# A change to a kernel

A Trainium2 kernel in raw Bass. Each change is traced through the code before it is run; then its result is given, and at the end why.

## The inputs

From the reference program:

~~~python
kernel_name = 'mk_recurrent_d2_jaxref_r8_87fb24'
~~~

The reference program's inputs, by name, type and shape:

~~~text
L0_attn_x: float32 [4, 256, 256]
L0_attn_Wq: float32 [256, 512]
L0_attn_Wk: float32 [256, 128]
L0_attn_Wv: float32 [256, 128]
L0_attn_Wo: float32 [512, 256]
L0_attn_lambda_q1: float32 [16]
L0_attn_lambda_k1: float32 [16]
L0_attn_lambda_q2: float32 [16]
L0_attn_lambda_k2: float32 [16]
L0_attn_gn_w: float32 [512]
L0_attn_gn_b: float32 [512]
L0_ffn_gate_w: float32 [16, 256]
L0_ffn_w1: float32 [16, 176, 256]
L0_ffn_w2: float32 [16, 256, 176]
L0_ffn_w3: float32 [16, 176, 256]
L0_ffn_sw1: float32 [352, 256]
L0_ffn_sw2: float32 [256, 352]
L0_ffn_sw3: float32 [352, 256]
L1_attn_Wqkv: float32 [768, 256]
L1_attn_bqkv: float32 [768]
L1_attn_Wo: float32 [256, 256]
L1_attn_bo: float32 [256]
L1_ffn_gate_weight: float32 [8, 256]
L1_ffn_w1: float32 [8, 256, 256]
L1_ffn_w2: float32 [8, 256, 256]
~~~

## The kernel

This version passes the check below. Parts that the changes do not touch are left out, as marked.

~~~python
from contextlib import ExitStack
import concourse.bass as bass
from concourse import mybir
import numpy as np
P = 128
ALU = mybir.AluOpType
ACT = mybir.ActivationFunctionType
F32 = mybir.dt.float32
I32 = mybir.dt.int32
U32 = mybir.dt.uint32
BF16 = mybir.dt.bfloat16
AX_X = mybir.AxisListType.X
BATCH, SEQ, D = 4, 256, 256
TILES = BATCH * SEQ // P
HALVES = SEQ // P
KD = D // P
DH = 16
# ... lines 18 to 20 left out
PARTS = 3
STACK = 6 * DH
DEEP = STACK + PARTS
SCALE = DH ** -0.5
E0, SHARED, F0 = 16, 2, 176
EXPERTS0 = E0 + SHARED
FH = F0 // 2
TOP = 2
TOKENS = BATCH * SEQ
SLOT_TILES0 = (TOP * TOKENS + E0 * (P - 1)) // P
# ... lines 31 to 43 stand in the diff
QUAD = 32
QUADS = P // QUAD
UNITS_MAX = 8
ROPE_COLS = HALVES * 2 * DH
# ... lines 48 to 72 left out
        at = C_ROPE + layer * ROPE_COLS
# ... lines 74 to 93 left out
        self.banks, self.full, self.free, self.order, self.at = banks, full, free, [], {}
    def plan(self, key, engine):
        ordinal = 1 + sum(e == engine for e, _ in self.order)
        self.at[key] = len(self.order)
        self.order.append((engine, ordinal))
    def bank(self, key):
        return self.banks[self.at[key] % len(self.banks)]
    def wait_free(self, pe, key):
        before = self.at[key] - len(self.banks)
        if before >= 0:
            engine, ordinal = self.order[before]
            pe.wait_ge(self.free[engine], ordinal)
    def wait_full(self, eng, key):
        eng.wait_ge(self.full, self.at[key] + 1)
    def emptied(self, key):
        engine, ordinal = self.order[self.at[key]]
        return self.free[engine], ordinal
    def wait_drained(self, pe, keys=None):
# ... lines 112 to 115 left out
def program(nc, x_d, consts_d, wqkv0_d, wo0_d, lam_d, gn_d, gate0_d, w13_d, w2_d,
            wqkv1_d, bqkv_d, wo1_d, bo_d, gate1_d, f1a_d, f1b_d, out_d, x0_slots_d, y0_slots_d, x1_slots_d, y1_slots_d):
    with ExitStack() as ctx:
        def sb(name, shape, dt=F32):
            return ctx.enter_context(nc.sbuf_tensor(name, shape, dt))
        def sem(name):
            return ctx.enter_context(nc.semaphore(name))
        banks = [ctx.enter_context(nc.psum_tensor(f"bank{i}", [P, 512], F32)) for i in range(8)]
        class Arena:
            def __init__(self, name, words):
                self.t, self.words, self.at = sb(name, [P, words]), words, 0
            def piece(self, shape, dt=F32):
                n = int(np.prod(shape))
                words = n if dt == F32 else (n + 1) // 2
                assert self.at + words <= self.words, (self.at, words, self.words)
                v = self.t[:, self.at:self.at + words]
                self.at += words
                if dt != F32:
                    v = v.bitcast(dt)
                if len(shape) > 1:
                    names = "abcdef"[:len(shape)]
                    v = v.rearrange(f"p ({' '.join(names)}) -> p {' '.join(names)}", **dict(zip(names, shape)))
                return v
            def restart(self):
                self.at = 0
# ... lines 141 to 146 left out
        ones = sb("ones", [P, P], BF16)
        head_mean = cst[:, C_HEAD:C_HEAD + P]
        odd, even = cst[:, C_ODD:C_ODD + 1], cst[:, C_ODD + 1:C_ODD + 2]
        xnT = sb("xnT", [P, KD, TILES, P])
        xres = sb("xres", [P, TILES, D])
        wqkv = sb("wqkv", [P, KD, 3 * D])
# ... lines 153 to 158 left out
        bqkv, bo = shared[:, 0:3 * D], shared[:, 3 * D:4 * D]
# ... lines 160 to 166 left out
        moe = Arena("moe", EXPERTS0 * KD * (2 * F0 + D))
        w13 = moe.piece([EXPERTS0, KD, 2 * F0])
        w2 = moe.piece([EXPERTS0, 2, D])
        moe.restart()
        f1a = moe.piece([E1, KD, F1])
# ... lines 172 to 184 stand in the diff
        masks = work.piece([C_TABLES - C_KEPT])
        sc0 = wo[:, 0:3, :].rearrange("p c d -> p (c d)").rearrange("p (k n) -> p k n", k=6)
        zeros = wo[:, 3, :]
# ... lines 188 to 203 stand in the diff
        nmax = work.piece([32])
        nmax_r = work.piece([32])
        nparts = work.piece([2, PARTS * 32], BF16)
        nT = work.piece([2, P], BF16)
        work.restart()
        xs = work.piece([4, D])
# ... lines 210 to 219 left out
        ld = {n: sem("ld_" + n) for n in ("tables", "cst", "wqkv", "wo", "gate", "lam", "gn", "bias", "w13", "w2",
# ... lines 221 to 259 left out
        def attention_state(n, maps, kgroups, vheads, vwidth, kof):
# ... lines 261 to 269 left out
            a.st = Ring(banks[4:6], sem(p + "st_full"), act=sem(p + "st_free"))
            a.po = Ring(banks[7:8], sem(p + "po_full"), act=sem(p + "po_free_act"))
            a.valued = sem(p + "valued")
            a.sums_free = sem(p + "sums_free")
            a.onorm = sem(p + "onorm")
            a.stacked = sem(p + "stacked")
            a.nmax = sem(p + "nmax")
            a.rows = [sem(p + "rows0"), sem(p + "rows1")]
            a.ones = sem(p + "ones")
            a.cut = sem(p + "cut")
# ... lines 280 to 350 stand in the diff
                    a.pj.plan((kind, w), "dve")
                elif kind == "out":
                    a.pj.plan(("o", w), "act" if n == 0 else "dve")
# ... lines 354 to 361 stand in the diff
                    a.po.plan(("o", w[0], w[1] // 2), "act")
            return a
        attns = [attention_state(0, 32, 8, 4, 32, lambda m: m // 4),
                 attention_state(1, 16, 16, 16, 16, lambda m: m)]
        def rope_tables(a, half):
# ... lines 367 to 372 left out
            return a.tail[at:at + 1] if at >= 0 else []
        def back_at(n, lag):
            return [t for t in range(TILES) if max(SLOT_TILES0 + 7 + t, SLOT_TILES0 + 4 + 2 * t) + lag == n]
# ... lines 376 to 382 stand in the diff
        def pick_of(a, j):
            at = C_PICK + QUAD * (UNITS_MAX if a.n == 1 and j == 0 else j)
            return cst[:, at:at + QUAD]
        sums = banks[6][:, 0:SEQ]
# ... lines 387 to 418 left out
        def _(sp):
# ... lines 420 to 424 left out
            sp.dma_start(gate[:, :, :], gate0_d).then_inc(ld["gate"], 16)
            sp.dma_start(gate1[:, :, :], gate1_d).then_inc(ld["gate"], 16)
            sp.dma_start(wqkv[:, :, :], wqkv0_d).then_inc(ld["wqkv"], 16)
            sp.dma_start(lamv[:, :, :], lam_d.partition_broadcast(P)).then_inc(ld["lam"], 16)
            sp.dma_start(gn[:, :, :], gn_d).then_inc(ld["gn"], 16)
            sp.dma_start(tables, consts_d[:, C_TABLES:]).then_inc(ld["tables"], 16)
            sp.wait_ge(zeroed, 1)
            for j in range(SLOT_TILES0):
                sp.dma_start(x0_slots_d[j * P:j * P + P, :], zeros).then_inc(filled, 16)
            for j in range(SLOT_TILES1):
# ... lines 435 to 442 stand in the diff
            def maximum_rows(a, tiles):
# ... lines 444 to 456 stand in the diff
            for n in range(SLOT_TILES0 + 5):
                if n < SLOT_TILES0:
                    if n >= 4:
                        m0.xt.wait_full(sp, n - 4)
                    sp.dma_start(xs[:, n % 4, :], x0_slots_d[n * P:n * P + P, :]).then_inc(xs_loaded[n % 4], 16)
                if n >= 5:
                    j = n - 5
                    sp.wait_ge(*m0.dn.emptied(j))
                    sp.dma_start(y0_slots_d[j * P:j * P + P, :], ys[:, j % 4, :]).then_inc(ys_stored[j % 4], 16)
            sp.wait_ge(*a0.pj.emptied(("o", TILES - 1)))
            sp.dma_start(wqkv[:, :, :], wqkv1_d).then_inc(ld["wqkv1"], 16)
            sp.dma_start(wo[:, 0:2, :], wo1_d).then_inc(ld["wo1"], 16)
            sp.dma_start(bqkv, bqkv_d.partition_broadcast(P)).then_inc(ld["bias"], 16)
            sp.dma_start(bo, bo_d.partition_broadcast(P)).then_inc(ld["bias"], 16)
# ... lines 471 to 480 stand in the diff
                    row = e * CAPACITY + at
                    sp.dma_start(y1_slots_d[row:row + n, :], ys1[0:n, e % 2, c, :]).then_inc(ys1_stored[e % 2], 16)
            for i in range(TILES):
# ... lines 484 to 487 left out
        def _(pe):
            def layer_norm(q, xn_t):
                for g in range(TILES // 2):
                    q.tp.wait_free(pe, g)
                    bank = q.tp.bank(g)
                    for u in range(2):
                        i = 2 * g + u
                        pe.wait_ge(q.xn, i + 1)
                        for k in range(KD):
                            mm = nc.tensor.transpose(bank[:, (2 * u + k) * P:(2 * u + k + 1) * P],
                                                     xn_t[:, i, k * P:(k + 1) * P], ident)
                    mm.then_inc(q.tp.full, 1)
            def logits(a):
                pe.wait_ge(ld["gate"], 32)
                norms[a.n].tp.wait_drained(pe)
                key = ("logits", a.n)
                a.pj.wait_free(pe, key)
                experts, weights = ((E0, gate), (E1, gate1))[a.n]
                for i in range(TILES):
                    for k in range(KD):
# ... lines 508 to 523 stand in the diff
                a.pj.wait_free(pe, key)
                for u in range(8):
                    mm = nc.tensor.transpose(bfv(a.pj.bank(key))[0:STACK, u, :],
# ... lines 527 to 537 stand in the diff
                a.s.wait_free(pe, (b, q))
                bank = a.s.bank((b, q))
                n = P * (half + 1)
                view = bank[:, :].rearrange("p (m s) -> p m s", s=n)
                nc.tensor.matmul(view[:, :, half * P:half * P + P], identb[:, :],
# ... lines 543 to 577 stand in the diff
                a.pj.wait_free(pe, key)
                n = PARTS * a.maps
                nc.tensor.transpose(bfv(a.pj.bank(key))[0:n, 0, :], nparts[:, i % 2, 0:n], identb[:, :])\
                    .then_inc(a.pj.full, 1)
            def value(a, b, j):
# ... lines 583 to 589 left out
                probs = [pT[a.st.at[(b, j, u)] % 6] for u in range(3)]
                o0 = c * SEQ if a.n == 0 else 0
                first = a.n == 0 or c == 0
                for keys in range(2):
                    t0 = keys * P
                    moving = [probs[2][:, r * P:r * P + P] if keys else probs[r // 2][:, (r % 2) * SEQ:(r % 2) * SEQ + SEQ]
                              for r in range(QUADS)]
                    for r in range(QUADS):
                        q = QUAD * r
                        mm = nc.tensor.matmul(a.po.bank(key)[q:q + QUAD, o0 + t0:o0 + SEQ], value_columns(a, b, keys, j, r),
# ... lines 600 to 613 left out
                nc.tensor.matmul(a.pj.bank(key)[:, 0:4], head_mean, gn_mv[:, :, 0] if kind == "mean" else gn_vin,
                                 start=True, stop=True).then_inc(a.pj.full, 1)
            def out(a, i):
# ... lines 617 to 621 left out
                for c in range(a.pairs):
                    mm = nc.tensor.matmul(a.pj.bank(key)[:, 0:D], zT[:, c, half * P:half * P + P], wo[:, c, :],
                                          start=(c == 0), stop=(c == a.pairs - 1))
                mm.then_inc(a.pj.full, 1)
            def ranks(a):
# ... lines 627 to 630 left out
                for i in range(TILES + 1):
                    for j in range(min(i + 1, TILES)):
                        mm = nc.tensor.matmul(a.pj.bank(key)[:, i * experts:(i + 1) * experts],
                                              (triu if j == i else ones)[:, :], hot[:, j * experts:(j + 1) * experts],
                                              start=(j == 0), stop=(j == min(i, TILES - 1)))
                mm.then_inc(a.pj.full, 1)
            def down(e):
                for c, (at, n) in enumerate(DN1):
                    m1.dn.wait_free(pe, (e, c))
                    for f in range(2):
                        mm = nc.tensor.matmul(m1.dn.bank((e, c))[0:n, 0:D], gelT[:, e, f, at:at + n],
                                              f1b[:, e, f, :], start=(f == 0), stop=(f == 1))
                        if f == 1:
                            mm.then_inc(m1.dn.full, 1)
# ... lines 645 to 651 stand in the diff
                        scores(a, *w)
                    elif kind == "exp":
                        exp_scores(a, *w)
                    elif kind == "rows":
                        rows(a, w)
# ... lines 657 to 761 left out
        def _(act):
            def copy(dst, src):
                return nc.scalar.activation(dst, src, ACT.Copy)
            def layer_norm(q):
                for g in range(TILES // 2):
                    q.tp.wait_full(act, g)
                    copy(xnT[:, :, 2 * g:2 * g + 2, :].rearrange("p k u t -> p u k t"),
                         q.tp.bank(g)[:, :].rearrange("p (u k t) -> p u k t", u=2, k=KD)).then_inc(q.tp.free["act"], 1)
            def attention(a, steps):
                for kind, w in steps:
                    if kind == "choose":
                        act.wait_ge(norms[a.n].expin, 1)
                        sc = (sc0, sc1)[a.n]
                        nc.scalar.activation(sc[:, 1, :], sc[:, 0, :], ACT.Exp).then_inc(norms[a.n].expd, 1)
# ... lines 776 to 787 stand in the diff
                        if w >= 2:
                            for p in range(2):
                                done = [i for i in range(w - 1) if (i // HALVES) % 2 == p]
                                if done:
                                    act.wait_ge(a.rows[p], 16 * PARTS * len(done))
                        a.pj.wait_full(act, ("rows", w))
# ... lines 794 to 807 stand in the diff
                        if b >= 1:
                            act.wait_ge(a.onorm, a.pairs * (b - 1) + p + 1)
                        a.po.wait_full(act, key)
                        copy(raw_of(a, p), a.po.bank(key)[:, 0:a.wide]).then_inc(a.po.free["act"], 1)
                        if p == a.pairs - 1:
                            if b >= 1:
                                act.wait_ge(a.onorm, a.pairs * b)
                            act.wait_ge(a.valued, a.units * (b + 1))
                            copy(inverse, sums).then_inc(a.sums_free, 1)
                    elif kind == "z":
                        act.wait_ge(a.scaled, w + 1)
                        for c in range(a.pairs):
                            last = nc.scalar.activation(zT[:, c, :], zT[:, c, :], ACT.Identity,
                                                        scale=gn_scale[:, c:c + 1], bias=gn_bias[:, c:c + 1])
# ... lines 822 to 876 left out
        def _(pool):
            nc.gpsimd.memset(zeros, 0.0).then_inc(zeroed, 1)
            nc.gpsimd.memset(ones[:, :], 1.0).then_inc(s_ones, 1)
            nc.gpsimd.memset(minus_half, -0.5).then_inc(s_ones, 1)
            pool.wait_ge(s_ones, 2)
            zero_fill = pool.to_reg(0.0)
            def power(ready, n, done, count, dst, src, width):
                pool.wait_ge(ready, n)
                nc.gpsimd.tensor_tensor(dst, src, minus_half[:, 0:width], ALU.pow).then_inc(done, 1)
                pool.wait_ge(done, count)
            def ones_beside(a):
                if a.n == 1:
# ... lines 889 to 909 stand in the diff
                    elif kind == "send":
                        send(x1_slots_d, slot1_in[:, w:w + 1], xn1[:, w, :], sent1)
                    elif kind == "ranks":
                        pool.wait_ge(filled, 16 * (SLOT_TILES0 + SLOT_TILES1))
                        pool.wait_ge(norms[a.n].routed, 1)
            def send(slots_d, slot, src, done):
# ... lines 916 to 940 left out
        def _(dve):
            chain = [0]
            def link(ins):
                chain[0] += 1
                ins.then_inc(dve_c, 1)
                dve.wait_ge(dve_c, chain[0])
# ... lines 947 to 972 left out
            def logits(a):
# ... lines 974 to 985 left out
            def first_largest(v, over, experts, src, dst):
                link(nc.vector.tensor_reduce(r8a, src, AX_X, ALU.max))
                link(nc.vector.tensor_tensor(dst, src, over(r8a), ALU.is_ge))
                count = iota[:, 0:experts].unsqueeze(1).to_broadcast([P, TILES, experts])
# ... lines 990 to 999 stand in the diff
                    h = DH // 2
                    nc.vector.tensor_tensor(rot_b[:, g0:g1, 0:h], src[:, :, h:DH],
# ... lines 1002 to 1053 stand in the diff
                n = P * (half + 1)
                nc.vector.tensor_reduce(nmax[:, ms[0]:ms[-1] + 1], a.s.bank((b, q))[:, :].rearrange("p (m s) -> p m s", s=n),
                                        AX_X, ALU.max, negate=True).then_inc(a.s.free["dve"], 1)
                last = a.units - 1 if half == 0 else 3 * a.units - 1
                if q != last:
# ... lines 1059 to 1061 left out
                dve.wait_ge(*a.s.emptied((b, q)))
                if i >= 2:
                    a.pj.wait_full(dve, ("rows", i - 2))
                parts = nparts[:, i % 2, 0:PARTS * m].rearrange("p (k m) -> p k m", m=m)
# ... lines 1066 to 1070 left out
            def recip(a, b):
# ... lines 1072 to 1104 left out
                nc.vector.tensor_copy(gn_mean, a.pj.bank(("mean", b))[:, 0:4]).then_inc(a.pj.free["dve"], 1)
# ... lines 1106 to 1111 left out
                nc.vector.tensor_scalar(gn_ve, a.pj.bank(("variance", b))[:, 0:4], EPS, None, ALU.add)\
# ... lines 1113 to 1176 left out
            def slots1(a):
# ... lines 1178 to 1196 left out
                nc.vector.tensor_tensor(slot1_in[:, :], r8a, kept, ALU.add).then_inc(norms[1].routed, 1)
            def rows_out(e):
                for c, (at, n) in enumerate(DN1):
# ... lines 1200 to 1202 left out
                    nc.vector.tensor_copy(ys1[0:n, e % 2, c, :], m1.dn.bank((e, c))[0:n, 0:D]).then_inc(m1.dn.free["dve"], 1)
            def attention(a, steps):
                for kind, w in steps:
# ... lines 1206 to 1212 stand in the diff
                        recip(a, w)
                    elif kind == "norm":
                        norm(a, *w)
                    elif kind == "logits":
                        logits(a)
# ... lines 1218 to 1316 left out
    def kt(a, parts=P):
# ... lines 1318 to 1326 left out
    w1, w3, w2 = f("L0_ffn_w1"), f("L0_ffn_w3"), f("L0_ffn_w2")
    up = np.concatenate([w1, w3], axis=1)
    down = w2.transpose(0, 2, 1)
# ... lines 1330 to 1333 left out
    down = np.concatenate([down, sdown]).reshape(EXPERTS0, 2, FH, D).transpose(2, 0, 1, 3)
# ... lines 1335 to 1356 left out
    slots = [nc.dram_tensor(n, (rows, D), F32, kind="Internal").ap()
             for n, rows in (("x0_slots", SLOT_TILES0 * P), ("y0_slots", SLOT_TILES0 * P),
                             ("x1_slots", SLOTS1 + TOKENS), ("y1_slots", SLOTS1))]
# ... lines 1360 to 1362 left out
~~~

## The check

Each version is built for the chip and then run in the instruction-level simulator with its race detector on. The run must end, and the outputs must be finite and agree with the reference within bounds. A version can fail by a data race, a semaphore race, a deadlock, NaN or inf, wrong values, a read of memory that it has not written, or a refusal by the build. The simulator fills memory that was never written with NaN and refuses most reads of bytes that still belong to an earlier tile.

## Change 1, to the kernel above

~~~diff
--- before.py
+++ after.py
@@ -31,13 +31,16 @@
 E1, F1 = 8, 256
 CAPACITY = 160
 SCHEDULE = (
-    dict(maxima=(2, 1, 1, 3, 4, 4, 4, 5), project1=0, project1_at=2, rotate1=0, rotate1_at=2,
-         parts1=(2, 2, 2, 3, 3), rows0=0, rows1=(8, 0), recip=0, norm=(0, 1, 2, 3), mean=3, variance=4,
-         scale=5, out0=6, out1=7, project0=4, rotate0=4, parts0=(8, 8, 8, 8, 8),
-         choose=(0, 4), ranks=(0, 5), send=(1, 0, 1)),
-    dict(maxima=(2, 1, 6, 3), project1=0, project1_at=0, rotate1=0, rotate1_at=0, parts1=(1, 1, 1, 1), rows0=0,
-         rows1=(4, 2), recip=0, norm=(0, 1), out0=2, out1=3, project0=2, rotate0=2,
-         parts0=(4, 4, 4, 4), choose=(1, 0), ranks=(1, 3), send=(2, 0, 2)),
+    dict(project=((0, 1), (0, 2)), rotate=((0, 2), (0, 3)), split=(1, 1), stack=(1, 1),
+         parts=((2, 1), (2, 2), (2, 3), (3, 1), (3, 2)), next_tile=4, rows=((3, 1), (8, 1)),
+         recip=(1, 1), norm=((2, 2), (3, 2), (4, 2), (5, 2)), mean=(6, 1), variance=(6, 3), scale=(7, 2),
+         out=((7, 3), (8, 1)), logits=(0, 3), choose=(1, 3), ranks=(3, 3),
+         send=tuple((16 + i, 3) for i in range(8)), down=()),
+    dict(project=((0, 1), (0, 2)), rotate=((0, 2), (0, 3)), split=(0, 3), stack=(0, 3),
+         parts=((1, 1), (1, 2), (1, 2), (1, 3)), next_tile=2, rows=((1, 3), (4, 1)),
+         recip=(1, 1), norm=((1, 2), (1, 3)), mean=None, variance=None, scale=None,
+         out=((2, 2), (2, 3)), logits=(0, 3), choose=(1, 3), ranks=(3, 3),
+         send=tuple((8 + i // 2, 3) for i in range(8)), down=(21, 21, 21, 22, 22, 22, 23, 23)),
 )
 SLOTS1 = E1 * CAPACITY
 SLOT_TILES1 = SLOTS1 // P
@@ -172,13 +175,15 @@
         f1b = moe.piece([E1, F1 // P, D])
         s1 = moe.piece([TILES, D])
         xs1 = moe.piece([SLOT_TILES1, D])
+        xn1 = moe.piece([TILES, D])
+        sc1 = moe.piece([6, TILES * E1])
+        third1 = moe.at
         xs1T = moe.piece([KD, SLOTS1])
         gelT = xs1.rearrange("p t d -> p (t d)").rearrange("p (e m t) -> p e m t", e=E1, m=F1 // P)
         ys1 = moe.piece([2, 2, D])
-        xn1 = moe.piece([TILES, D])
-        sc1 = moe.piece([6, TILES * E1])
         y_back1 = moe.piece([TILES, D])
-        work = Arena("work", 21408)
+        padded_here = moe.piece([4 * SEQ])
+        work = Arena("work", 21664)
         work.at = 40 * SEQ + 40 * 6 * DH // 2 + 2 * 40 * DH
         x_in = work.piece([TILES, D])
         xn = xres[:, :, :]
@@ -188,16 +193,22 @@
         tables = shared[:, 0:C_COLS - C_TABLES]
         tally = shared[:, 2 * D:2 * D + SLOT_TILES0 * E0]
         work.restart()
-        qkT = work.piece([2, 40, SEQ], BF16)
+        qk_words = 40 * SEQ // 2
+        work.piece([2 * qk_words])
+        def qk_piece(words, groups):
+            return words[:, 0:groups * SEQ // 2].bitcast(BF16).rearrange("p (g t) -> p g t", t=SEQ)
+        late_w2 = EXPERTS0 - 10
+        qk_homes = ((work.t[:, 0:qk_words], work.t[:, qk_words:2 * qk_words], moe.t[:, moe.words - qk_words:]),
+                    (work.t[:, 0:qk_words], work.t[:, qk_words:2 * qk_words], moe.t[:, third1:third1 + 16 * SEQ]))
+        qkT = [[qk_piece(home, groups) for home in homes] for homes, groups in zip(qk_homes, (40, 32))]
         stack = work.piece([40, 6, DH], BF16)
         rotary = work.piece([2 * 40 * DH])
         rot_a, rot_b = (rotary[:, k * 40 * DH:(k + 1) * 40 * DH].rearrange("p (g d) -> p g d", d=DH) for k in range(2))
         pT = [work.piece([512]) for _ in range(6)]
-        vals0 = work.piece([3, HALVES, 4 * QUAD])
+        vals0 = work.piece([BATCH, HALVES, 4 * QUAD])
         o_raw = work.piece([4 * 512])
         rot_x = o_raw[:, 512:1024].rearrange("p (g d) -> p g d", d=DH)
-        words1 = 40 * SEQ // 2
-        padded1 = [work.t[:, 32 * SEQ // 2:words1], work.t[:, words1 + 32 * SEQ // 2:2 * words1], o_raw[:, 1024:2048]]
+        padded1 = [work.t[:, 16 * SEQ:qk_words], work.t[:, qk_words + 16 * SEQ:2 * qk_words], o_raw[:, 1024:2048], padded_here]
         zT = work.piece([4, SEQ])
         inverse = work.piece([SEQ])
         spread = work.piece([2 * SEQ])
@@ -280,71 +291,68 @@
             a.stat = sem(p + "stat")
             a.gpow, a.z = sem(p + "gpow"), sem(p + "z")
             a.scaled = sem(p + "scaled")
-            a.ones_all = 1 if n == 0 else 1 + len(padded1)
+            a.ones_all = len(qkT[n]) + (len(padded1) if n else 0)
+            a.split = sem(p + "split")
             u = a.units
             queries, keys = list(range(maps // 8)), list(range(maps // 8, a.tgroups))
-            a.order, a.order0 = keys + queries, queries + keys
-            begins = []
-            steps = [("project", 0), ("rotate", 0), ("logits", n)] + [("part", (0, g)) for g in a.order0]
-            for b in range(BATCH + 2):
-                slots = [[[], [], []] for _ in range(u + 1)]
-                c = SCHEDULE[n]
-                if b < BATCH:
-                    slots[c["project1"]][c["project1_at"]] += [("project", 2 * b + 1)]
-                    slots[c["rotate1"]][c["rotate1_at"]] += [("rotate", 2 * b + 1)]
-                    for k, g in enumerate(a.order):
-                        slots[c["parts1"][k]][1] += [("part", (2 * b + 1, g))]
-                    q = 0
-                    for j, count in enumerate(c["maxima"]):
-                        slots[j][1] += [("max", (b, q + k)) for k in range(count)]
-                        if q < u <= q + count:
-                            slots[j + c["rows0"]][2] += [("rows", 2 * b)]
-                        q += count
-                    slots[c["rows1"][0]][c["rows1"][1]] += [("rows", 2 * b + 1)]
-                if b >= 2:
-                    i0, i1 = 2 * b - 4, 2 * b - 3
-                    slots[c["recip"]][2] += [("recip", b - 2)]
-                    for k, j in enumerate(c["norm"]):
-                        slots[j][2] += [("norm", (b - 2, k))]
-                    if n == 0:
-                        slots[c["mean"]][2] += [("mean", b - 2)]
-                        slots[c["variance"]][2] += [("variance", b - 2)]
-                        slots[c["scale"]][2] += [("scale", b - 2), ("z", b - 2)]
-                    slots[c["out0"]][2] += [("out", i0)]
-                    slots[c["out1"]][2] += [("out", i1)]
-                if b == c["choose"][0]:
-                    slots[c["choose"][1]][2] += [("choose", n)]
-                if b == c["ranks"][0]:
-                    slots[c["ranks"][1]][2] += [("ranks", n)]
-                if b + 1 < BATCH:
-                    slots[c["project0"]][2] += [("project", 2 * b + 2)]
-                    slots[c["rotate0"]][2] += [("rotate", 2 * b + 2)]
-                    for k, g in enumerate(a.order0):
-                        slots[c["parts0"][k]][2 if c["parts0"][k] < u else 0] += [("part", (2 * b + 2, g))]
-                if b == c["send"][0]:
-                    for i in range(TILES):
-                        slots[c["send"][1] + i // c["send"][2]][2] += [("send", i)]
-                begins.append(len(steps))
-                for j, (before, maxima, after) in enumerate(slots):
-                    steps += before
-                    if 0 < b <= BATCH and j < u:
-                        steps += [("exp", (b - 1, j))]
-                    if n == 1 and b == BATCH:
-                        steps += [("down", e) for e in range(3 * j, min(3 * j + 3, E1))]
-                    steps += maxima
-                    if 0 < b <= BATCH and j > 0:
-                        steps += [("value", (b - 1, j - 1))]
-                    steps += after
+            a.order = keys + queries
+            c = SCHEDULE[n]
+            slots = [[[], [], [], []] for _ in range((BATCH + 4) * u)]
+            def put(at, step, base=0):
+                slots[base + at[0]][at[1]].append(step)
+            for b in range(BATCH):
+                here = b * u
+                for half in range(HALVES):
+                    i, base = 2 * b + half, here + half * c["next_tile"]
+                    for at, use in zip(c["project"], ("q", "kv")):
+                        put(at, ("project", (i, use)), base)
+                    for at, use in zip(c["rotate"], ("q", "kv")):
+                        put(at, ("rotate", (i, use)), base)
+                    if i == 0:
+                        put(c["logits"], ("logits", n))
+                    put(c["split"], ("split", i), base)
+                    put(c["stack"], ("stack", i), base)
+                    for at, g in zip(c["parts"], a.order):
+                        put(at, ("part", (i, g)), base)
+                    put(c["rows"][half], ("rows", i), here + u)
+                    put(c["out"][half], ("out", i), here + 3 * u)
+                put(c["recip"], ("recip", b), here + 3 * u)
+                for k, at in enumerate(c["norm"]):
+                    put(at, ("norm", (b, k)), here + 3 * u)
+                if n == 0:
+                    put(c["mean"], ("mean", b), here + 3 * u)
+                    put(c["variance"], ("variance", b), here + 3 * u)
+                    put(c["scale"], ("scale", b), here + 3 * u)
+                    put(c["scale"], ("z", b), here + 3 * u)
+            put(c["choose"], ("choose", n))
+            put(c["ranks"], ("ranks", n))
+            for i, at in enumerate(c["send"]):
+                put(at, ("send", i))
+            for e, j in enumerate(c["down"]):
+                put((j, 3), ("down", e))
+            steps, cut = [], None
+            for j, (early, middle, late, last) in enumerate(slots):
+                maxima, exps, values = j - u, j - 2 * u - 1, j - 2 * u - 2
+                if exps == (BATCH - 1) * u:
+                    cut = len(steps)
+                inner = [("max", (maxima // u, 3 * (maxima % u) + k)) for k in range(3)] if 0 <= maxima < BATCH * u else [None] * 3
+                outer = [("exp", (*divmod(exps, u), k)) for k in range(3)] if 0 <= exps < BATCH * u else [None] * 3
+                steps += [*early, outer[0], outer[1], inner[0]]
+                if 0 <= values < BATCH * u:
+                    steps += [("value", divmod(values, u))]
+                steps += [*middle, outer[2], inner[1], *late, inner[2], *last]
+            steps = [step for step in steps[:cut] if step] + ["cut"] + [step for step in steps[cut:] if step]
+            cut = steps.index("cut")
+            steps.remove("cut")
             rest = steps.index(("value", (BATCH - 1, a.units - 1))) + 1
-            start = rest if n == 0 else begins[BATCH]
+            start = rest if n == 0 else cut
             a.started = {"s": [w for kind, w in steps[:start] if kind == "max"],
-                         "st": [(*w, c) for kind, w in steps[:start] if kind == "exp" for c in range(3)],
+                         "st": [w for kind, w in steps[:start] if kind == "exp"],
                          "po": [("o", w[0], w[1] // 2) for kind, w in steps[:start] if kind == "value" and w[1] % 2]}
             a.steps, a.last, a.tail = steps[:start], steps[start:rest], steps[rest:]
             for kind, w in steps:
                 if kind == "project":
-                    a.pj.plan(("q", w), "dve")
-                    a.pj.plan(("kv", w), "dve")
+                    a.pj.plan((w[1], w[0]), "dve")
                 elif kind == "part":
                     a.pj.plan(("t", *w), "act")
                 elif kind in ("mean", "variance", "logits", "ranks"):
@@ -354,8 +362,7 @@
                 elif kind == "max":
                     a.s.plan(w, "dve")
                 elif kind == "exp":
-                    for u in range(3):
-                        a.st.plan((*w, u), "act")
+                    a.st.plan(w, "act")
                 elif kind == "rows":
                     a.pj.plan(("rows", w), "act")
                 elif kind == "value" and w[1] % 2 == 0:
@@ -376,7 +383,7 @@
         def hot_of(n):
             return ((sc0, E0), (sc1, E1))[n][0][:, 5, :].bitcast(BF16)[:, 0:TILES * (E0, E1)[n]]
         def values_of(a, b):
-            kept = vals0[:, b % 3] if a.n == 0 else padded1[b % 3].rearrange("p (h n) -> p h n", h=HALVES)
+            kept = vals0[:, b] if a.n == 0 else padded1[b].rearrange("p (h n) -> p h n", h=HALVES)
             return kept.rearrange("p h (v w) -> p h v w", w=QUAD)
         def value_columns(a, b, keys, j, r):
             return values_of(a, b)[:, keys, j // 2 if a.n == 0 else 4 * j + r, :]
@@ -435,8 +442,7 @@
                 sp.dma_start(x1_slots_d[j * P:j * P + P, :], zeros).then_inc(filled, 16)
             for e in range(0, EXPERTS0, 3):
                 sp.dma_start(w13[:, e:e + 3], w13_d[:, e:e + 3]).then_inc(ld["w13"], 16)
-            for e in range(0, EXPERTS0, 6):
-                sp.dma_start(w2[0:FH, e:e + 6], w2_d[:, e:e + 6]).then_inc(ld["w2"], 16)
+            sp.dma_start(w2[0:FH, 0:late_w2], w2_d[:, 0:late_w2]).then_inc(ld["w2"], 16)
             sp.wait_ge(norms[0].routed, 1)
             sp.wait_ge(filled, 16 * (SLOT_TILES0 + SLOT_TILES1))
             sp.dma_start(wo[:, :, :], wo0_d).then_inc(ld["wo"], 16)
@@ -444,13 +450,16 @@
                 for i in tiles:
                     b, half = divmod(i, HALVES)
                     sp.wait_ge(*a.pj.emptied(("rows", i)))
-                    if b >= 2:
-                        sp.wait_ge(a.st.full, a.st.at[(b - 2, a.units - 1, 2)] + 1)
+                    if b >= 3:
+                        sp.wait_ge(a.st.full, a.st.at[(b - 3, a.units - 1, 2)] + 1)
                     for k in range(PARTS):
-                        sp.dma_start(qkT[STACK + k:STACK + k + 1, b % 2, 0:a.maps, half * P:half * P + P],
+                        sp.dma_start(qkT[a.n][b % 3][STACK + k:STACK + k + 1, 0:a.maps, half * P:half * P + P],
                                      nT[k * a.maps:(k + 1) * a.maps, i % 2, :]).then_inc(a.rows[b % 2], 16)
             maximum_rows(attns[0], range(TILES))
             a0 = attns[0]
+            a0.st.wait_full(sp, (2, a0.units - 1, 2))
+            for e in range(late_w2, EXPERTS0, 5):
+                sp.dma_start(w2[0:FH, e:e + 5], w2_d[:, e:e + 5]).then_inc(ld["w2"], 16)
             a0.st.wait_full(sp, (BATCH - 1, a0.units - 1, 2))
             sp.dma_start(x_again, x_d.rearrange("(t p) d -> p t d", p=P)).then_inc(ld["x2"], 16)
             sp.wait_ge(sent0, 16 * TOP * TILES)
@@ -471,10 +480,10 @@
             m0.dn.wait_full(sp, N0 - 1)
             sp.dma_start(f1a, f1a_d).then_inc(ld["f1"], 16)
             sp.dma_start(f1b, f1b_d).then_inc(ld["f1"], 16)
-            maximum_rows(attns[1], range(TILES - 2))
+            maximum_rows(attns[1], range(TILES - 3))
             sp.wait_ge(sent1, 16 * TILES)
             sp.dma_start(xs1, x1_slots_d[0:SLOTS1, :].rearrange("(t p) d -> p t d", p=P)).then_inc(xs1_loaded, 16)
-            maximum_rows(attns[1], range(TILES - 2, TILES))
+            maximum_rows(attns[1], range(TILES - 3, TILES))
             for e in range(E1):
                 for c, (at, n) in enumerate(DN1):
                     sp.wait_ge(*m1.dn.emptied((e, c)))
@@ -508,16 +517,14 @@
                         mm = nc.tensor.matmul(a.pj.bank(key)[:, i * experts:(i + 1) * experts], xnT[:, k, i, :],
                                               weights[:, k, :], start=(k == 0), stop=(k == KD - 1))
                 mm.then_inc(a.pj.full, 1)
-            def project(a, i):
-                cols = {"q": slice(0, 512), "kv": slice(512, 768)}
-                for use, n in (("q", 512), ("kv", 256)):
-                    key = (use, i)
-                    a.pj.wait_free(pe, key)
-                    for k in range(KD):
-                        mm = nc.tensor.matmul(a.pj.bank(key)[:, 0:n], xnT[:, k, i, :], wqkv[:, k, cols[use]],
-                                              start=(k == 0), stop=(k == KD - 1))
-                        if k == KD - 1:
-                            mm.then_inc(a.pj.full, 1)
+            def project(a, i, use):
+                cols = slice(0, 512) if use == "q" else slice(512, 768)
+                key = (use, i)
+                a.pj.wait_free(pe, key)
+                for k in range(KD):
+                    mm = nc.tensor.matmul(a.pj.bank(key)[:, 0:cols.stop - cols.start], xnT[:, k, i, :], wqkv[:, k, cols],
+                                          start=(k == 0), stop=(k == KD - 1))
+                mm.then_inc(a.pj.full, 1)
             def part(a, i, g):
                 pe.wait_ge(a.stacked, i + 1)
                 key = ("t", i, g)
@@ -527,11 +534,11 @@
                                              stack[:, 8 * g + u].rearrange("p s d -> p (s d)"), identb[:, :])
                 mm.then_inc(a.pj.full, 1)
             def transposed(a, i, m):
-                order = a.order if i % 2 else a.order0
-                last = max(order.index(m // 8), max(order.index(g) for g in range(a.maps // 8, a.tgroups)))
-                pe.wait_ge(*a.pj.emptied(("t", i, order[last])))
+                last = max(a.order.index(m // 8), max(a.order.index(g) for g in range(a.maps // 8, a.tgroups)))
+                pe.wait_ge(*a.pj.emptied(("t", i, a.order[last])))
             def scores(a, b, q):
                 half, ms = max_use(a, q)
+                qk = qkT[a.n][b % 3]
                 transposed(a, 2 * b + half, ms[-1])
                 if half:
                     transposed(a, 2 * b, ms[-1])
@@ -543,35 +550,32 @@
                                  neg_ts[:, :].unsqueeze(1).to_broadcast([P, len(ms), P]),
                                  start=True, stop=False, skip_group_check=True)
                 for u, m in enumerate(ms):
-                    mm = nc.tensor.matmul(view[:, u, :], qkT[0:STACK, b % 2, m, half * P:half * P + P],
-                                          qkT[0:STACK, b % 2, a.maps + a.kof(m), 0:n],
+                    mm = nc.tensor.matmul(view[:, u, :], qk[0:STACK, m, half * P:half * P + P],
+                                          qk[0:STACK, a.maps + a.kof(m), 0:n],
                                           start=False, stop=True, skip_group_check=True)
                     if m == ms[-1]:
                         mm.then_inc(a.s.full, 1)
-            def exp_scores(a, b, j):
-                pe.wait_ge(a.rows[b % 2], 16 * PARTS * HALVES * (b // 2 + 1))
-                pe.wait_ge(a.ones, a.ones_all)
-                for u in range(3):
-                    key = (b, j, u)
-                    a.st.wait_free(pe, key)
-                    bank = a.st.bank(key)
-                    if u < 2:
-                        keys, ms, t0, n = 0, (4 * j + 2 * u, 4 * j + 2 * u + 1), 0, SEQ
-                    else:
-                        keys, ms, t0, n = 1, range(4 * j, 4 * j + 4), P, P
-                    view = bank[:, :].rearrange("p (m t) -> p m t", t=n)
-                    if a.n == 0:
-                        nc.tensor.matmul(view, qkT[0:DEEP, b % 2, a.maps + j, keys * P:keys * P + P],
-                                         qkT[0:DEEP, b % 2, ms[0]:ms[-1] + 1, t0:t0 + n],
-                                         start=True, stop=True).then_inc(a.st.full, 1)
-                        continue
-                    for v, m in enumerate(ms):
-                        mm = nc.tensor.matmul(view[:, v, :],
-                                              qkT[0:DEEP, b % 2, a.maps + a.kof(m), keys * P:keys * P + P],
-                                              qkT[0:DEEP, b % 2, m, t0:t0 + n],
-                                              start=True, stop=True)
-                        if m == ms[-1]:
-                            mm.then_inc(a.st.full, 1)
+            def exp_scores(a, b, j, u):
+                qk = qkT[a.n][b % 3]
+                if u == 0:
+                    pe.wait_ge(a.rows[b % 2], 16 * PARTS * HALVES * (b // 2 + 1))
+                    pe.wait_ge(a.ones, a.ones_all)
+                key = (b, j, u)
+                a.st.wait_free(pe, key)
+                bank = a.st.bank(key)
+                if u < 2:
+                    keys, ms, t0, n = 0, (4 * j + 2 * u, 4 * j + 2 * u + 1), 0, SEQ
+                else:
+                    keys, ms, t0, n = 1, range(4 * j, 4 * j + 4), P, P
+                view = bank[:, :].rearrange("p (m t) -> p m t", t=n)
+                if a.n == 0:
+                    nc.tensor.matmul(view, qk[0:DEEP, a.maps + j, keys * P:keys * P + P],
+                                     qk[0:DEEP, ms[0]:ms[-1] + 1, t0:t0 + n], start=True, stop=True).then_inc(a.st.full, 1)
+                    return
+                for v, m in enumerate(ms):
+                    mm = nc.tensor.matmul(view[:, v, :], qk[0:DEEP, a.maps + a.kof(m), keys * P:keys * P + P],
+                                          qk[0:DEEP, m, t0:t0 + n], start=True, stop=True)
+                mm.then_inc(a.st.full, 1)
             def rows(a, i):
                 pe.wait_ge(a.nmax, i + 1)
                 key = ("rows", i)
@@ -645,7 +649,7 @@
             def attention(a, steps):
                 for kind, w in steps:
                     if kind == "project":
-                        project(a, w)
+                        project(a, *w)
                     elif kind == "part":
                         part(a, *w)
                     elif kind == "max":
@@ -776,12 +780,11 @@
                     elif kind == "part":
                         i, g = w
                         b, half = divmod(i, HALVES)
-                        if b >= 2:
-                            unit = 2 * g + 1 if g < a.maps // 8 else a.units - 1
-                            act.wait_ge(a.st.full, a.st.at[(b - 2, unit, 2)] + 1)
+                        if b >= 3:
+                            act.wait_ge(a.st.full, a.st.at[(b - 3, a.units - 1, 2)] + 1)
                         key = ("t", i, g)
                         a.pj.wait_full(act, key)
-                        copy(qkT[0:STACK, b % 2, 8 * g:8 * g + 8, half * P:half * P + P],
+                        copy(qkT[a.n][b % 3][0:STACK, 8 * g:8 * g + 8, half * P:half * P + P],
                              bfv(a.pj.bank(key))[0:STACK, :, :]).then_inc(a.pj.free["act"], 1)
                     elif kind == "rows":
                         b = w // HALVES
@@ -794,14 +797,12 @@
                         n = PARTS * a.maps
                         copy(nT[0:n, w % 2, :], bfv(a.pj.bank(("rows", w)))[0:n, 0, :]).then_inc(a.pj.free["act"], 1)
                     elif kind == "exp":
-                        for u in range(3):
-                            key = (*w, u)
-                            at = a.st.at[key]
-                            if at >= 6:
-                                act.wait_ge(a.valued, at // 3 - 1)
-                            a.st.wait_full(act, key)
-                            nc.scalar.activation(pT[at % 6], a.st.bank(key)[:, :], ACT.Exp, scale=SCALE)\
-                                .then_inc(a.st.free["act"], 1)
+                        at = a.st.at[w]
+                        if at >= 6:
+                            act.wait_ge(a.valued, at // 3 - 1)
+                        a.st.wait_full(act, w)
+                        nc.scalar.activation(pT[at % 6], a.st.bank(w)[:, :], ACT.Exp, scale=SCALE)\
+                            .then_inc(a.st.free["act"], 1)
                     elif kind == "value" and w[1] % 2:
                         b, p = w[0], w[1] // 2
                         key = ("o", b, p)
@@ -889,21 +890,33 @@
                     for kept in padded1:
                         nc.gpsimd.memset(kept, 0.0).then_inc(a.ones, 1)
                     pool.wait_ge(a.ones, len(padded1))
-                nc.gpsimd.memset(qkT[STACK:P, :, a.maps:a.groups, :], 1.0).then_inc(a.ones, 1)
+                for qk in qkT[a.n]:
+                    nc.gpsimd.memset(qk[STACK:P, a.maps:a.groups, :], 1.0).then_inc(a.ones, 1)
                 pool.wait_ge(a.ones, a.ones_all)
             def attention(a, steps):
                 for kind, w in steps:
                     if kind == "variance":
                         power(*a.pj.emptied((kind, w)), a.gpow, w + 1, gn_rs, gn_ve, 4)
                     elif kind == "exp":
-                        for u in range(3):
-                            key = (*w, u)
-                            maps, n = (2, SEQ) if u < 2 else (4, P)
-                            pool.wait_ge(*a.st.emptied(key))
-                            probs = pT[a.st.at[key] % 6].rearrange("p (m t) -> p m t", t=n)[:, :, 0:P]
-                            nc.gpsimd.affine_select(probs, probs, [[0, maps], [1, P]], ALU.is_ge, zero_fill, base=0,
-                                                    channel_multiplier=-1).then_inc(a.cut, 1)
-                        pool.wait_ge(a.cut, a.st.at[key] + 1)
+                        maps, n = (2, SEQ) if w[2] < 2 else (4, P)
+                        pool.wait_ge(*a.st.emptied(w))
+                        probs = pT[a.st.at[w] % 6].rearrange("p (m t) -> p m t", t=n)[:, :, 0:P]
+                        nc.gpsimd.affine_select(probs, probs, [[0, maps], [1, P]], ALU.is_ge, zero_fill, base=0,
+                                                channel_multiplier=-1).then_inc(a.cut, 1)
+                        if w[2] == 2:
+                            pool.wait_ge(a.cut, a.st.at[w] + 1)
+                    elif kind == "stack":
+                        m, ng = a.maps, a.groups
+                        pool.wait_ge(a.split, w + 1)
+                        nc.gpsimd.tensor_copy(stack[:, 0:m, 1:3, :], stack[:, 0:m, 0:1, :].to_broadcast([P, m, 2, DH]))
+                        nc.gpsimd.tensor_copy(stack[:, m:ng, 3, :], stack[:, m:ng, 0, :])
+                        nc.gpsimd.tensor_copy(stack[:, m:ng, 5, :], stack[:, m:ng, 0, :])
+                        nc.gpsimd.tensor_copy(stack[:, 0:m, 3, :], stack[:, 0:m, 4, :])
+                        nc.gpsimd.tensor_copy(stack[:, m:ng, 1, :], stack[:, m:ng, 4, :])
+                        nc.gpsimd.tensor_tensor(stack[:, 0:m, 5, :], rot_a[:, 0:m, :], stack[:, 0:m, 4, :], ALU.subtract)
+                        nc.gpsimd.tensor_tensor(stack[:, m:ng, 2, :], rot_a[:, m:ng, :], stack[:, m:ng, 4, :], ALU.subtract)\
+                            .then_inc(a.stacked, 1)
+                        pool.wait_ge(a.stacked, w + 1)
                     elif kind == "send" and a.n == 0:
                         for c in range(TOP):
                             send(x0_slots_d, slot0[:, w, c:c + 1], xn[:, w, :], sent0)
@@ -990,10 +1003,9 @@
                 link(nc.vector.tensor_tensor(dst, dst, count, ALU.mult))
                 link(nc.vector.tensor_reduce(r8a, dst, AX_X, ALU.max))
                 link(nc.vector.tensor_tensor(dst, dst, over(r8a), ALU.is_ge))
-            def rotated(a, i):
+            def rotated(a, i, use):
                 b, half = divmod(i, HALVES)
                 cos, sin = rope_tables(a, half)
-                nq = 32 if a.n == 0 else 32
                 def rotate(src, g0, g1):
                     n = g1 - g0
                     nc.vector.tensor_tensor(rot_a[:, g0:g1, :], src, cos.unsqueeze(1).to_broadcast([P, n, DH]), ALU.mult)
@@ -1002,52 +1014,44 @@
                                             sin[:, 0:h].unsqueeze(1).to_broadcast([P, n, h]), ALU.mult)
                     return nc.vector.tensor_tensor(rot_b[:, g0:g1, h:DH], src[:, :, 0:h],
                                                    sin[:, h:DH].unsqueeze(1).to_broadcast([P, n, h]), ALU.mult)
-                a.pj.wait_full(dve, ("q", i))
-                first = a.pj.bank(("q", i))[:, :].rearrange("p (g d) -> p g d", d=DH)
-                if a.n == 0:
-                    rotate(first, 0, nq).then_inc(a.pj.free["dve"], 1)
-                else:
+                key = (use, i)
+                a.pj.wait_full(dve, key)
+                bank = a.pj.bank(key)
+                dst = values_of(a, b)[:, half]
+                if use == "q":
+                    if i:
+                        dve.wait_ge(a.stacked, i)
+                    first = bank[:, :].rearrange("p (g d) -> p g d", d=DH)
+                    if a.n == 0:
+                        rotate(first, 0, 32).then_inc(a.pj.free["dve"], 1)
+                        return
                     nc.vector.tensor_tensor(rot_x, first, bqkv[:, 0:512].rearrange("p (g d) -> p g d", d=DH), ALU.add)\
                         .then_inc(a.pj.free["dve"], 1)
-                    dve.wait_ge(*a.pj.emptied(("q", i)))
-                    link(rotate(rot_x, 0, nq))
-                a.pj.wait_full(dve, ("kv", i))
-                second = a.pj.bank(("kv", i))
-                v0 = 2 * D // 4 if a.n == 0 else 0
-                if a.n == 0:
-                    rotate(second[:, 0:v0].rearrange("p (g d) -> p g d", d=DH), nq, a.groups)
-                if b >= 3:
-                    dve.wait_ge(a.valued, a.units * (b - 2))
-                dst = values_of(a, b)[:, half]
-                if a.n == 0:
-                    nc.vector.tensor_copy(dst, second[:, v0:v0 + D // 2].rearrange("p (v w) -> p v w", w=a.vw))\
+                    dve.wait_ge(*a.pj.emptied(key))
+                    link(rotate(rot_x, 0, 32))
+                elif a.n == 0:
+                    rotate(bank[:, 0:D // 2].rearrange("p (g d) -> p g d", d=DH), 32, a.groups)
+                    nc.vector.tensor_copy(dst, bank[:, D // 2:D].rearrange("p (v w) -> p v w", w=a.vw))\
                         .then_inc(a.pj.free["dve"], 1)
                 else:
                     if i == 0:
-                        dve.wait_ge(a.ones, a.ones_all)
+                        dve.wait_ge(a.ones, len(padded1))
                     def by_parity(x, c, w0):
                         return x.rearrange("p (g c q) w -> p g c q w", g=a.pairs, c=2)[:, :, c, :, w0:w0 + DH]
-                    vals, bias = (x.rearrange("p (v w) -> p v w", w=DH) for x in (second[:, 0:D], bqkv[:, 512:768]))
+                    vals, bias = (x.rearrange("p (v w) -> p v w", w=DH) for x in (bank[:, 0:D], bqkv[:, 512:768]))
                     for c in range(2):
                         last = nc.vector.tensor_tensor(by_parity(dst, c, c * DH), by_parity(vals, c, 0),
                                                        by_parity(bias, c, 0), ALU.add)
                     last.then_inc(a.pj.free["dve"], 1)
+            def split(a, i):
+                ng = a.groups
                 dve.wait_ge(*a.pj.emptied(("kv", i)))
-                ng, m = a.groups, a.maps
                 link(nc.vector.tensor_tensor(rot_a[:, 0:ng, :], rot_a[:, 0:ng, :], rot_b[:, 0:ng, :], ALU.add))
                 if i:
-                    a.pj.wait_full(dve, ("t", i - 1, (a.order if i % 2 == 0 else a.order0)[-1]))
+                    a.pj.wait_full(dve, ("t", i - 1, a.order[-1]))
                 link(nc.vector.tensor_copy(stack[:, 0:ng, 0, :], rot_a[:, 0:ng, :]))
                 link(nc.vector.tensor_tensor(rot_a[:, 0:ng, :], rot_a[:, 0:ng, :], stack[:, 0:ng, 0, :], ALU.subtract))
-                nc.vector.tensor_copy(stack[:, 0:m, 1:3, :], stack[:, 0:m, 0:1, :].to_broadcast([P, m, 2, DH]))
-                link(nc.vector.tensor_copy(stack[:, 0:ng, 4, :], rot_a[:, 0:ng, :]))
-                nc.vector.tensor_copy(stack[:, m:ng, 3, :], stack[:, m:ng, 0, :])
-                nc.vector.tensor_copy(stack[:, m:ng, 5, :], stack[:, m:ng, 0, :])
-                nc.vector.tensor_copy(stack[:, 0:m, 3, :], stack[:, 0:m, 4, :])
-                nc.vector.tensor_copy(stack[:, m:ng, 1, :], stack[:, m:ng, 4, :])
-                nc.vector.tensor_tensor(stack[:, 0:m, 5, :], rot_a[:, 0:m, :], stack[:, 0:m, 4, :], ALU.subtract)
-                nc.vector.tensor_tensor(stack[:, m:ng, 2, :], rot_a[:, m:ng, :], stack[:, m:ng, 4, :], ALU.subtract)\
-                    .then_inc(a.stacked, 1)
+                nc.vector.tensor_copy(stack[:, 0:ng, 4, :], rot_a[:, 0:ng, :]).then_inc(a.split, 1)
             def row_max(a, b, q):
                 half, ms = max_use(a, q)
                 a.s.wait_full(dve, (b, q))
@@ -1206,7 +1210,9 @@
                     if kind == "down":
                         rows_out(w)
                     elif kind == "rotate":
-                        rotated(a, w)
+                        rotated(a, *w)
+                    elif kind == "split":
+                        split(a, w)
                     elif kind == "max":
                         row_max(a, *w)
                     elif kind == "recip":
~~~

### Trace

1. The hunks, in order.
 - SCHEDULE becomes (slot, phase) pairs.
 - The moe arena moves `xn1`/`sc1` ahead of `xs1T` and adds `third1` and `padded_here`. The work arena grows from 21408 to 21664 words.
 - `qkT` becomes three homes per layer. `vals0` goes from 3 to 4 entries and `padded1` from 3 to 4.
 - The step generator is rewritten, with `cut`, `started` and per-bank `exp` steps.
 - SP splits the w2 load, changes the reuse guard to `b >= 3`, and moves the xs1 load earlier in the row order.
 - PE gets `project(a, i, use)` and one-bank `exp_scores`.
 - ACT's part guard changes.
 - Pool takes over the stack building and one affine_select per step.
 - DVE is divided into `rotated(..., use)` and `split`.

2. Space. moe has 18*2*(352+256) = 21888 words. Layer 1 pieces: f1a 4096, f1b 8192, s1 10240, xs1 12800, xn1 14848, sc1 15232 = `third1`, xs1T 17792, ys1 18816, y_back1 20864, padded_here 21888. This fits exactly. Work: vals0 grows from 768 to 1024 words, +256, and the arena grows by 256. Both assertions hold.

3. Does layer 0's third home collide with loaded weights? It is words 16768..21888. w2 starts at 12672 with 512 words per expert, so 16768 is expert 8 = `late_w2`. Early experts 0..7 end at 16768. Experts 8..17 load in two DMAs after `a0.st.wait_full(sp, (2, a0.units - 1, 2))`. Batch 2 is the only user of home 2, and PE runs its scores before its last exp matmul. The number of w2 DMAs is 3 as before, so 48 stays the total.

4. Layer 1's third home is 15232..19328, over xs1T, ys1 and the front of y_back1. With u=4, batch 2's exps sit in slots 17..20 and `cut` is at slot 21, so every PE read of that home is in `a.steps`. `down` starts at slot 21, so ys1 comes later on PE. Matmuls complete in program order, as the Trainium skill's TensorE page says, so copies of later transposes follow those reads. The lines emitting xs1T are left out.

5. The memset of `padded_here` covers 128 partitions at 20864..21888, which are w2 experts 16 and 17. What orders it after layer 0's down matmuls? The call of `ones_beside` is left out. The first two padded1 pieces and the first two homes' ones lie in work words that `xs` and its neighbours use in layer 0's MoE, so the call already has to follow that phase in some form. No printed line shows a failure. The ones in the third home touch partitions 96..127 only, and w2 uses 88.

6. Home reuse. Batch 3 returns to home 0. ACT waits `a.st.at[(b - 3, a.units - 1, 2)] + 1`, and SP waits the same. Layer 0: batch 0's last exp is at slot 24, tile 6's first part at 26. Layer 1: slots 12 and 13. The producer comes first, so neither a cycle nor an early overwrite arises.

7. `a.rows[b % 2]`: can batch 2's increments meet batch 0's wait, now that the `b >= 2` guard is gone? SP issues tile 4 only after `emptied(("rows", 4))`. PE's rows 4 is at slot 27 in layer 0, after exps in 17..24; in layer 1 it is slot 13 phase 3 against 9..12. PE has passed batch 0's wait by then. Batch 1 against tile 6 in layer 1: 17 phase 3 against 13..16. Ordered.

8. Pool stack. DVE links slot 0 and the subtract, then the slot 4 copy increments `a.split`. Pool waits w+1, reads slots 0, 4 and rot_a, and writes 1, 2, 3, 5; none reads another's output. The last op increments `stacked`. Each Q7 core is FIFO on its own partitions and completion needs all eight, so the last op finishing covers the earlier ones. WAR: `rotated` for "q" waits `stacked >= i` before rot_a is overwritten, and split waits `("t", i - 1, a.order[-1])` before stack is. Operands are all SBUF, legal for Pool.

9. Maxima and rows. Layer 0's half 0 ends at q=7, slot base+2, with rows at base+3. Half 1 ends at q=23, base+7, with rows at base+8. Layer 1: q=3 is the first max of base+1, with rows at phase 3; q=11 at base+3, rows at base+4. Exp begins one slot after rows half 1. All producers lead.

10. Values and norms. Layer 0 value(b,7) is at 8b+25, recip at 8b+25 middle, after it. Norms come at +26..29. ACT's value(b+1,1) needs `onorm`: it is at 8b+27 and norm 0 at 8b+26. p=1: 29 against 27. Layer 1: value(b,3) 4b+13, recip same slot middle, norms same slot, next odd value 4b+15. No cycle. The tail of layer 0 is still recip, four norms, mean, variance, scale, z, two outs.

11. pT: exp k waits `valued >= k-1`, that is units to k-2. Value k-2 was issued in the preceding slot. Six buffers hold two units. Value k-1 waits on Pool's cuts from the previous slot.

12. Removed waits. `valued` before value writes goes because `vals0[:, b]` and `padded1[b]` are one per batch. Layer 1's first value write waits 4 padded memsets, and Pool waits those before the ones, so 4 cannot be met by others. `ones_all` is 3 and 7.

13. The cut in layer 1. Slot 20 holds value (2,2), while value (2,3) is in slot 21, after the cut. So bank 7's group ("o",2,1), opened by c=0, stays open across the phase between `a.steps` and `a.last`, and `started["po"]` omits it since only odd units count. If that phase wrote bank 7, sums would be lost. The banks of layer 1's MoE rings are in left-out lines, so no fault is shown. The old cut closed the group; this is the riskiest change.

14. SP order in layer 1: tiles 0..4, then `sent1`, then 5..7. Sends are at slots 8..11, rows 4 at 13, rows 5 at 16. SP is never waiting for something behind its own later row DMA.

15. Weighing. The riskiest new overlays are the third homes, closed by the late w2 wait and by the cut. The open bank 7 group and `padded_here` remain dependent on unseen lines. No printed line yields a failure, so a pass is forecast with moderate confidence.

Verdict before the run: it passes the check (chance of passing: 62 in 100).

### Result

The version failed with a data race.

~~~text
RaceCondition: Single-core race (core 0)
READ(work) without proper synchronization with prior op WRITE(work) which is DVE instruction #762, but this READ is only synchronized with DVE instructions through #761.
Prior Instruction I-9146 : DVE TensorTensor wait:S[a1_stacked]>=7 out=[dt.float32@work_set+18048:[[21664, 128], [1, 512]]] in=[dt.float32@bank1_set:[[512, 128], [1, 512]], dt.float32@shared_set:[[1024, 128], [1, 512]]] op=AluOpType.add  update:S[a1_pj_free_dve]++1
Current Instruction I-9148 : DVE TensorTensor wait:S[a1_pj_free_dve]>=17 out=[dt.float32@work_set+12160:[[21664, 128], [1, 512]]] in=[dt.float32@work_set+18048:[[21664, 128], [1, 512]], dt.float32@cst_set+224:[[706, 128], [0, 32], [1, 16]]] op=AluOpType.mult 
~~~

## Trying a fix

At tile 7 the multiply reads `rot_x` after waiting for `a1_pj_free_dve` 17, which does not cover DVE write #762, the bias add. `plan` numbers frees at `project` steps, but DVE frees at `rotate` steps. In layer 1, q0-q6 and kv0-kv6 give 14, logits 15, ranks 16, ("q", 7) 17. Slot 14 also holds `out` 0 and 1. Plan order is q7, out0, kv7, out1; DVE order is out0, q7, out1, kv7. Out0's free therefore supplies 17. Likewise out1 supplies the 19 for which `split` waits on kv7. The new layer 1 `out=((2, 2), (2, 3))` set this off. Both outs must leave the project-to-rotate interval. Phase 1 puts them before q7, since batch 0 is appended first, and leaves `down` after them.

~~~diff
--- before.py
+++ after.py
@@ -40,5 +40,5 @@
          parts=((1, 1), (1, 2), (1, 2), (1, 3)), next_tile=2, rows=((1, 3), (4, 1)),
          recip=(1, 1), norm=((1, 2), (1, 3)), mean=None, variance=None, scale=None,
-         out=((2, 2), (2, 3)), logits=(0, 3), choose=(1, 3), ranks=(3, 3),
+         out=((2, 1), (2, 1)), logits=(0, 3), choose=(1, 3), ranks=(3, 3),
          send=tuple((8 + i // 2, 3) for i in range(8)), down=(21, 21, 21, 22, 22, 22, 23, 23)),
 )
~~~

Plan and DVE order both become out0, out1, q7, kv7, so each free count names its own bank. The outs still follow the slot 13 norms, and the tail keeps its order. Layer 0 has ACT outs and no DVE bank use inside its project intervals. No space total changes. The main risk is a second fault after the cut: the open bank 7 group, or the reuse of moe words by left-out lines. Chance of passing: 76 in 100.

The patched version passed the check.

The run confirms that the race is gone and that no second fault shows in the simulator; the patched version was not run on a chip. The patch cures the fault by realigning counts, with no added wait, and gives up the outs' separate phases. The forecast's "no DVE bank use inside its project intervals" is false: maxima drain `a.s` banks there; no `a.pj` bank but the tile's own q and kv banks is drained. Numbering frees at `rotate` would also mend it.

## Why change 1 failed

The rule comes from the code and the message bears it out: a wait on `a.pj.emptied(key)` covers that key's read only if the read is among the first `ordinal` drains that DVE makes. Draining in the order of the plan ensures this. That DVE drains each layer 1 out's bank at its `out` step is taken from `a.pj.plan(...)`, since the draining lines are left out. Before the change, each `project` step was followed directly by its `rotate` step, so no other `pj` drain could come between.

The Trainium skill's VectorE page says DRAIN does not make a same-engine read-after-write safe, but its stale cases are a [P,1] scalar and a tile's tail. Harm to this full-tile read on a chip is not settled.

The trace in hindsight. No step compared the `pj` plan order with the order in which DVE drains it. Step 8 quoted the q rotation's `stacked` wait but not `dve.wait_ge(*a.pj.emptied(key))`, the guard between writing and reading `rot_x`. Step 10 placed recip and the norms for layer 1 and stopped before its outs.

Step 15's "No printed line yields a failure" is false: the new `SCHEDULE`, the step generator, `plan` and the wait in `rotated` are printed and together yield this one. It was assumed without checking that an ordinal names its own increment. Adding here + 3u + 2 for batch 0 and 12 + 2 for tile 7 gives the same slot both times, which prompts the comparison. PE's `wait_free` uses the same ordinals, so out0's free could also let PE reuse q7's bank before DVE has read it; the lines that set the size of the `pj` ring are left out.

The open group of step 13, value (2,2) before the cut and (2,3) after it, remains in the patched version, which passes.

To carry over. When a schedule is rewritten and waits use counts assigned in planning order, list for each counter the planned order and the order in which the engine really increments it, above all where one step plans a bank and a later step empties it.
